# A change to a kernel

A Trainium2 kernel in raw Bass. Each change is traced through the code before it is run; then its result is given, and at the end why.

## The inputs

From the reference program:

~~~python
kernel_name = 'mk_dlrm_tower_d1_rec_r8_147a77'
~~~

The reference program's inputs, by name, type and shape:

~~~text
dense_ctx: float32 [512, 16]
ids: int32 [512, 16]
tbl_0: float32 [1250, 256]
tbl_1: float32 [1250, 256]
tbl_2: float32 [12500, 256]
tbl_3: float32 [1000, 256]
tbl_4: float32 [12500, 256]
tbl_5: float32 [1250, 256]
tbl_6: float32 [12500, 256]
tbl_7: float32 [1000, 256]
tbl_8: float32 [1250, 256]
tbl_9: float32 [1250, 256]
tbl_10: float32 [1250, 256]
tbl_11: float32 [12500, 256]
tbl_12: float32 [12500, 256]
tbl_13: float32 [1250, 256]
tbl_14: float32 [12500, 256]
tbl_15: float32 [12500, 256]
W_top1: float32 [64, 512]
b_top1: float32 [512]
W_top2: float32 [512, 256]
b_top2: float32 [256]
W_top3: float32 [256, 1]
L0_rec_Ws: float32 [3, 16, 256]
L0_rec_bs: float32 [3, 16]
~~~

## The kernel

This version passes the check below.

~~~python
from contextlib import ExitStack
import numpy as np
import concourse.bass as bass
from concourse import mybir
F32 = mybir.dt.float32
I32 = mybir.dt.int32
ACT = mybir.ActivationFunctionType
ALU = mybir.AluOpType
AX = mybir.AxisListType
B, F, E = 512, 16, 256
P = 128
GB = P // F
NT = 4
TR = P // NT
UB = NT * GB
UC = UB * F
NU = B // UB
NV = 4
EC = E // P
PAIRS = F * (F - 1) // 2
QB = GB // 2
YC = QB * PAIRS
NS = NU + 1
H1, H2 = 512, 256
HC1, HC2 = H1 // P, H2 // P
VOCAB = [1250, 1250, 12500, 1000, 12500, 1250, 12500, 1000, 1250, 1250, 1250, 12500, 12500, 1250,
         12500, 12500]
FIRST_PAIR = {8: 0, 4: 64, 2: 96, 1: 112}
POOL_RECT = (5, 8)
POOL_ENDS = {0: (2, 8), 1: (3, 8), 2: (5, 8), NU - 2: (8, 8), NU - 1: (8, 8)}
ACT_SHARES = [GB, GB - 1, GB, GB - 1]
ACT_SHARE = {NU - 5: 7, NU - 4: 6, NU - 3: 4, NU - 2: 3, NU - 1: 5, NU: 2}
ROWS = 80
MLP = [(0, 8), (8, 5), (13, 3)]
MLP_RESULTS = (1, HC1, HC2, 1)
MLP_ORDER = [(0, 0), (1, 0), (0, 1), (0, 2), (1, 1), (0, 3), (1, 2), (1, 3),
             (2, 0), (2, 1), (2, 2), (2, 3)]
def pool_rect(n):
    return POOL_ENDS.get(n, POOL_RECT) if isinstance(n, int) else POOL_RECT
def dve_rects(n):
    a, b = pool_rect(n)
    left = [(8, a, 8, 0, 8)] if a < 8 else []
    left += [(8, 0, a, b, 8)] if b < 8 else []
    return [(4, 0, 4, 0, 4)], [(1, 0, 1, 0, 1)], left, [(2, 0, 2, 0, 2)]
def mlp_done(k, phase):
    return sum(MLP_RESULTS[p] for _, p in MLP_ORDER[:MLP_ORDER.index((k, phase))])
def act_share(s, slot=None):
    return ACT_SHARES[slot] if slot is not None else ACT_SHARE.get(s, ACT_SHARES[s % NV])
def dve_sums(s):
    return sum(act_share(k) < GB for k in range(s))
def build(nc, table, ids, vocab, ident, mask_g, mask_j, spread0, spread1, sel, w0, w1a, w2a, w2b, bias,
          w1, b1, w2, b2, w3, dense, out):
    ctx = ExitStack()
    with ctx:
        def sb(name, shape, dt=F32):
            return ctx.enter_context(nc.sbuf_tensor(name, shape, dt))
        def pb(name, shape):
            return ctx.enter_context(nc.psum_tensor(name, shape, F32))
        def sem(name):
            return ctx.enter_context(nc.semaphore(name))
        ids_sb = sb("ids_sb", [P, B // GB], I32)
        vocab_sb = sb("vocab_sb", [P, 3])
        idf = sb("idf", [P, B // GB])
        idneg = sb("idneg", [P, B // GB])
        idx = sb("idx", [P, B // GB], I32)
        X = sb("X", [P, NV, NT, E])
        XT = sb("XT", [P, NV, EC, UC])
        XX = sb("XX", [P, 2, EC, UC])
        PR = sb("PR", [P, 2, EC, UB, PAIRS])
        U = sb("U", [P, NS, GB, F])
        terms0 = sb("terms0", [P, NU, GB, F + 1])
        z0 = sb("z0", [P, NU * GB])
        zl = sb("zl", [P, NS + 1, GB])
        zl_cols = zl[:].rearrange("q s b -> q (s b)")
        zx = [sb(f"zx{k}", [P, GB, F]) for k in range(2)]
        prod = sb("prod", [P, GB, F, F])
        zeros = sb("zeros", [P, F * F])
        ident_sb = sb("ident_sb", [P, P])
        mask_g_sb = sb("mask_g_sb", [P, F])
        mask_j_sb = sb("mask_j_sb", [P, NT])
        spread_sb = [sb(f"spread{k}_sb", [P, P]) for k in range(2)]
        sel_sb = sb("sel_sb", [P, 4, ROWS])
        w0_sb = sb("w0_sb", [P, EC, TR])
        w1a_sb = sb("w1a_sb", [P, EC, TR])
        w2a_sb = sb("w2a_sb", [P, EC, TR])
        w2b_sb = sb("w2b_sb", [P, EC, TR])
        bias_sb = sb("bias_sb", [P, 3])
        bias2 = sb("bias2", [P, 1])
        w1_sb = sb("w1_sb", [P, H1])
        b1_sb = sb("b1_sb", [P, HC1])
        w2_sb = sb("w2_sb", [P, HC1, H2])
        b2_sb = sb("b2_sb", [P, HC2])
        w3_sb = sb("w3_sb", [P, HC2])
        zj = sb("zj", [P, 3, B])
        H = sb("H", [P, B])
        h1 = sb("h1", [P, HC1, B])
        h2 = sb("h2", [P, HC2, B])
        y_sb = sb("y_sb", [1, B])
        T = pb("T", [P, 2, EC, UC])
        Y = pb("Y", [P, 2, 512])
        YD = pb("YD", [P, 512])
        ZB = pb("ZB", [P, 512])
        zb = ZB[:, 0:GB * F].rearrange("q (b g) -> q b g", b=GB)
        mask_g_ps = ZB[:, GB * F:GB * F + F]
        ids_in = sem("ids_in")
        consts_in = sem("consts_in")
        weights_in = sem("weights_in")
        dense_in = sem("dense_in")
        index_ready = sem("index_ready")
        dve_step = sem("dve_step")
        bias2_ready = sem("bias2_ready")
        first_rows = [sem(f"first_rows{g}") for g in range(NT)]
        gathered = [sem(f"gathered{v}") for v in range(NV)]
        half_transposed = sem("half_transposed")
        half_ready = sem("half_ready")
        transposed = sem("transposed")
        xt_ready = sem("xt_ready")
        xx_ready = sem("xx_ready")
        dve_products = sem("dve_products")
        pool_products = sem("pool_products")
        yd_ready = sem("yd_ready")
        yd_read = sem("yd_read")
        y_ready = sem("y_ready")
        y_summed = sem("y_summed")
        mask_ready = sem("mask_ready")
        z0_ready = sem("z0_ready")
        zx_ready = sem("zx_ready")
        zb_ready = sem("zb_ready")
        prod_ready = sem("prod_ready")
        tail_prod = sem("tail_prod")
        act_summed = sem("act_summed")
        dve_summed = sem("dve_summed")
        zj_ready = sem("zj_ready")
        h_cleared = sem("h_cleared")
        mlp_psum = sem("mlp_psum")
        mlp_sbuf = sem("mlp_sbuf")
        stored = sem("stored")
        def wait(eng, s, value):
            if not isinstance(value, int) or value > 0:
                eng.wait_ge(s, value)
        def steps(engine, body):
            for v in range(NV):
                body(0, v)
            with engine.Fori(1, NU // NV - 1) as i:
                for v in range(NV):
                    body(i, v)
            for v in range(NV):
                body(NU // NV - 1, v)
        def mlp_psum_tiles(k, phase):
            w = MLP[k][1] * UB
            def split(tiles, n):
                return [tiles[c * len(tiles) // n][:, c % (n // len(tiles)) * w:
                                                   (c % (n // len(tiles)) + 1) * w]
                        for c in range(n)], True
            if k == 0:
                tiles = [([T[0:ROWS, 0, 0, 0:w]], False), split([T[:, 0, 0, :], T[:, 0, 1, :]], HC1),
                         ([T[:, 1, c, 0:w] for c in range(HC2)], False),
                         ([Y[0:1, 0, 0:w]], False)]
            elif k == 1:
                tiles = [([T[0:ROWS, 1, 0, 0:w]], False), split([T[:, 0, 0, :], T[:, 0, 1, :]], HC1),
                         split([T[:, 1, 0, :]], HC2), ([T[0:1, 0, 0, 0:w]], False)]
            else:
                tiles = [([ZB[0:ROWS, 0:w]], False),
                         ([Y[:, 0, 0:w], Y[:, 1, 0:w], T[:, 0, 0, 0:w], T[:, 0, 1, 0:w]], False),
                         ([T[:, 1, c, 0:w] for c in range(HC2)], False), ([YD[0:1, 0:w]], False)]
            return tiles[phase]
        def samples_of(s):
            return QB if isinstance(s, int) and s == NU else GB
        def stage_bias(s):
            return bias_sb[:, 2:3] if isinstance(s, int) and s == NU else bias_sb[:, 1:2]
        def slot_of(n, v):
            return None if isinstance(n, int) else (v - 2) % NV
        def rows_of(v, i):
            return 16 * NT * (i + 1 - (v == 0))
        def before(n, limit):
            return not isinstance(n, int) or n < limit
        def after(n, limit):
            return not isinstance(n, int) or n >= limit
        block = ctx.enter_context(nc.Block())
        @block.sync
        def _(sp):
            sp.dma_start(ids_sb[:], ids).then_inc(ids_in, 16)
            sp.dma_start(vocab_sb[:], vocab).then_inc(ids_in, 16)
            for tile, src in ((ident_sb, ident), (w0_sb, w0), (w1a_sb, w1a), (w2a_sb, w2a), (w2b_sb, w2b),
                              (bias_sb, bias), (mask_g_sb, mask_g), (mask_j_sb, mask_j),
                              (spread_sb[0], spread0), (spread_sb[1], spread1)):
                sp.dma_start(tile[:], src).then_inc(consts_in, 16)
            for tile, src in ((sel_sb, sel), (w1_sb, w1), (b1_sb, b1), (w2_sb, w2), (b2_sb, b2),
                              (w3_sb, w3)):
                sp.dma_start(tile[:], src).then_inc(weights_in, 16)
            sp.wait_ge(h_cleared, 1)
            sp.dma_start(H[96:96 + F, :], dense).then_inc(dense_in, 16)
            sp.wait_ge(mlp_sbuf, mlp_done(2, 3) + 1)
            sp.dma_start(out, y_sb[:]).then_inc(stored, 16)
            sp.wait_ge(stored, 16)
        HALF = UC // 2
        first_T = [T[:, 0, :, 0:HALF], Y[:, :, 0:HALF]]
        def multiply(eng, out, x0, x1, rect):
            h, f0, f1, g0, g1 = rect
            first = FIRST_PAIR[h]
            out = out[:, :, first:first + F // 2 * h].rearrange("q n (k f g) -> q n k f g", f=h,
                                                                g=h)
            if (f0, f1, g0, g1) == (0, h, 0, h):
                out = out.rearrange("q n k f g -> q n k (f g)")
            else:
                out = out[:, :, 0, f0:f1, g0:g1]
            x0 = x0.rearrange("q (n f x) -> q n f x", f=2 * h, x=1)[:, :, f0:f1, :]
            x1 = x1.rearrange("q (n x g) -> q n x g", g=2 * h, x=1)[:, :, :, h + g0:h + g1]
            shape = [P, x0.shape[1], f1 - f0, g1 - g0]
            return eng.tensor_tensor(out, x0.broadcast_to(shape), x1.broadcast_to(shape), ALU.mult)
        def multiply_unit(eng, v, rect):
            x = XT[:, v, :, :].rearrange("q c n -> q (c n)")
            x0 = x if eng is nc.gpsimd else T[:, v % 2, :, :].rearrange("q c n -> q (c n)")
            return multiply(eng, PR[:, v % 2, :, :, :].rearrange("q c b s -> q (c b) s"), x0, x,
                            rect)
        def multiply_half(half, c, rect):
            return multiply(nc.vector, PR[:, 0, c, half * UB // 2:(half + 1) * UB // 2, :],
                            first_T[half][:, c, :], XT[:, 0, c, half * HALF:(half + 1) * HALF],
                            rect)
        @block.gpsimd
        def _(pool):
            pool.wait_ge(index_ready, 1)
            def gather(n):
                wait(pool, transposed, n - NV + 1)
                wait(pool, gathered[n % NV], rows_of(n % NV, n // NV - 1))
                for g in range(NT):
                    pool.indirect_dma_start(
                        out=X[:, n % NV, g, :], out_offset=None, in_=table,
                        in_offset=bass.IndirectOffsetOnAxis(
                            ap=idx[:, NT * n + g:NT * n + g + 1], axis=0),
                    ).then_inc(gathered[n % NV] if n else first_rows[g], 16)
            gather(0)
            gather(1)
            gather(2)
            for n in range(NU):
                pool.wait_ge(xt_ready, n + 1)
                wait(pool, y_ready, 2 * (n - 1))
                a, b = pool_rect(n)
                multiply_unit(nc.gpsimd, n % NV, (8, 0, a, 0, b)).then_inc(pool_products, 1)
                if 1 <= n < NU - 2:
                    gather(n + 2)
        @block.scalar
        def _(act):
            def fill(n, v):
                act.wait_ge(transposed, n + 1)
                wait(act, dve_products, n - NV + 1)
                wait(act, pool_products, n - NV + 1)
                wait(act, yd_ready, n - NV + 2)
                act.activation(XT[:, v, :, :], T[:, v % 2, :, :], ACT.Copy).then_inc(xt_ready, 1)
            def square(n, v):
                act.wait_ge(xt_ready, n + 1)
                wait(act, yd_ready, n - 1)
                act.activation(XX[:, v % 2, :, :], XT[:, v, :, :], ACT.Square)\
                    .then_inc(xx_ready, 1)
            def read_yd(n):
                act.wait_ge(yd_ready, n + 1)
                act.activation(terms0[:, bass.ds(n, 1), :, 0:F], YD[:, 0:P], ACT.Relu,
                               bias=bias_sb[:, 0:1]).then_inc(yd_read, 1)
                act.activation(U[:, bass.ds(n, 1), :, :], YD[:, P:2 * P], ACT.Copy)\
                    .then_inc(yd_read, 1)
            def sum_y(n):
                for r in range(2):
                    act.wait_ge(y_ready, 2 * n + r + 1)
                    for b in range(QB):
                        y = Y[:, r, b * PAIRS:(b + 1) * PAIRS]
                        last = act.activation(
                            y, y, ACT.Relu, bias=bias2[:], scale=2.0,
                            accum_out=terms0[:, bass.ds(n, 1), r * QB + b, F:F + 1])
                last.then_inc(y_summed, 1)
            def sum_prod(s, slot=None):
                for b in range(act_share(s, slot)):
                    q = prod[:, b, :, :]
                    last = act.activation(q, q, ACT.Relu, bias=stage_bias(s),
                                          accum_out=zl[:, bass.ds(s + 1, 1), b:b + 1])
                last.then_inc(act_summed, 1)
            def mlp(k, phase):
                psum, whole = mlp_psum_tiles(k, phase)
                u0, nu = MLP[k]
                cols = slice(u0 * UB, (u0 + nu) * UB)
                size = MLP_RESULTS[phase]
                for c in range(size):
                    act.wait_ge(mlp_psum, mlp_done(k, phase) + (size if whole else c + 1))
                    if phase == 0:
                        ins = act.activation(H[0:ROWS, cols], psum[c], ACT.Copy)
                    elif phase == 1:
                        ins = act.activation(h1[:, c, cols], psum[c], ACT.Relu,
                                             bias=b1_sb[:, c:c + 1])
                    elif phase == 2:
                        ins = act.activation(h2[:, c, cols], psum[c], ACT.Relu,
                                             bias=b2_sb[:, c:c + 1])
                    else:
                        ins = act.activation(y_sb[:, cols], psum[c], ACT.Copy)
                    ins.then_inc(mlp_sbuf, 1)
            for h, filled, copied in ((0, half_transposed, half_ready), (1, transposed, xt_ready)):
                act.wait_ge(filled, 1)
                act.activation(XT[:, 0, :, h * HALF:(h + 1) * HALF], first_T[h], ACT.Copy)\
                    .then_inc(copied, 1)
            square(0, 0)
            act.wait_ge(consts_in, 16 * 10)
            act.wait_ge(bias2_ready, 1)
            def step(i, v):
                n = NV * i + v
                if before(n, NU - 1):
                    fill(n + 1, (v + 1) % NV)
                if after(n, 1):
                    read_yd(n - 1)
                if before(n, NU - 1):
                    square(n + 1, (v + 1) % NV)
                if after(n, 1):
                    sum_y(n - 1)
                if isinstance(n, int) and n == NU - 1:
                    act.wait_ge(weights_in, 16 * 6)
                    mlp(0, 0)
                if after(n, 2):
                    act.wait_ge(prod_ready, n - 1)
                    sum_prod(n - 2, slot_of(n, v))
            steps(nc.scalar, step)
            read_yd(NU - 1)
            sum_y(NU - 1)
            act.wait_ge(yd_ready, NU + 1)
            act.activation(U[:, NU, 0:QB, :], YD[:, P:P + QB * F], ACT.Copy).then_inc(yd_read, 1)
            mlp(1, 0)
            act.wait_ge(prod_ready, NU - 1)
            sum_prod(NU - 2)
            mlp(0, 1)
            act.wait_ge(tail_prod, 1)
            sum_prod(NU - 1)
            mlp(0, 2)
            mlp(1, 1)
            act.wait_ge(tail_prod, 2)
            sum_prod(NU)
            mlp(0, 3)
            mlp(1, 2)
            mlp(1, 3)
            for phase in range(4):
                mlp(2, phase)
        @block.vector
        def _(dve):
            chain = [0]
            def link(ins):
                chain[0] += 1
                ins.then_inc(dve_step, 1)
                dve.wait_ge(dve_step, chain[0])
            dve.wait_ge(ids_in, 32)
            link(dve.tensor_scalar(idneg[:], ids_sb[:], 0.0, vocab_sb[:, 0:1], ALU.is_lt, ALU.mult))
            link(dve.tensor_tensor(idf[:], ids_sb[:], idneg[:], ALU.add))
            link(dve.tensor_scalar(idneg[:], idf[:], 0.0, vocab_sb[:, 1:2], ALU.max, ALU.min))
            dve.tensor_scalar(idx[:], idneg[:], vocab_sb[:, 2:3], None, ALU.add)\
                .then_inc(index_ready, 1)
            dve.memset(H[:], 0.0).then_inc(h_cleared, 1)
            link(dve.memset(zeros[:], 0.0))
            link(dve.memset(zl[:, 0, :], 0.0))
            dve.wait_ge(consts_in, 16 * 10)
            dve.tensor_scalar(bias2[:], bias_sb[:, 0:1], 2.0, None, ALU.mult)\
                .then_inc(bias2_ready, 1)
            def spread(dst, src):
                dve.tensor_tensor(dst[:], src.broadcast_to([P, GB, F]),
                                  mask_g_ps.rearrange("q (x g) -> q x g", x=1)
                                  .broadcast_to([P, GB, F]), ALU.mult).then_inc(zx_ready, 1)
            def sum_z0(s):
                dve.wait_ge(yd_read, 2 * s + 2)
                dve.wait_ge(y_summed, s + 1)
                dve.tensor_reduce(z0[:, bass.ds(s * GB, GB)],
                                  terms0[:, bass.ds(s, 1), :, :], axis=AX.X, op=ALU.add)\
                    .then_inc(z0_ready, 1)
            def spread_z0(s):
                wait(dve, zb_ready, s)
                dve.wait_ge(z0_ready, s + 1)
                spread(zx[0], z0[:, bass.ds(s * GB, GB)].rearrange("q (b x) -> q b x", x=1))
            def wait_zl(s, i=None, v=None):
                wait(dve, act_summed, s)
                if isinstance(s, int):
                    wait(dve, dve_summed, dve_sums(s))
                else:
                    first = dve_sums(NV + v - 2)
                    each = sum(share < GB for share in ACT_SHARES)
                    dve.wait_ge(dve_summed, each * i + (first - each))
            def spread_zl(s, i=None, v=None):
                wait_zl(s, i, v)
                spread(zx[1], zl[:, bass.ds(s, 1), :].rearrange("q x b -> q b x"))
            def outer(s, b0, b1):
                nb = b1 - b0
                return dve.tensor_tensor(
                    prod[:, b0:b1, :, :],
                    U[:, bass.ds(s, 1), b0:b1, :].rearrange("q x b f -> q b f x")
                    .broadcast_to([P, nb, F, F]),
                    zb[:, b0:b1, :].rearrange("q b (x g) -> q b x g", x=1)
                    .broadcast_to([P, nb, F, F]), ALU.mult)
            def sum_prod(s, slot=None):
                dve.wait_ge(prod_ready, s + 1)
                for b in range(act_share(s, slot), samples_of(s)):
                    q = prod[:, b, :, :].rearrange("q f g -> q (f g)")
                    last = dve.scalar_tensor_tensor(
                        out=q, in0=q, scalar=stage_bias(s), in1=zeros[:], op0=ALU.add,
                        op1=ALU.max, accum_out=zl_cols[:, bass.ds((s + 1) * GB + b, 1)])
                last.then_inc(dve_summed, 1)
            def spread_all(k, l):
                u0, nu = MLP[k]
                nu -= l == 2 and u0 + nu == NU
                src = z0[:, u0 * GB:(u0 + nu) * GB] if l == 0 else \
                    zl[:, u0 + l:u0 + l + nu, :].rearrange("q s b -> q (s b)")
                dve.tensor_tensor(
                    zj[:, l, u0 * UB:(u0 + nu) * UB].rearrange("q (n j b) -> q n j b", n=nu, j=NT),
                    src.rearrange("q (n x b) -> q n x b", n=nu, x=1).broadcast_to([P, nu, NT, GB]),
                    mask_j_sb[:].rearrange("q (x j y) -> q x j y", x=1, y=1)
                    .broadcast_to([P, nu, NT, GB]), ALU.mult).then_inc(zj_ready, 1)
            def spread_last():
                dve.tensor_tensor(
                    zj[:, 2, (NU - 1) * UB:].rearrange("q (j h b) -> q j h b", j=NT, h=2),
                    zl[:, NS, 0:QB].rearrange("q (x y b) -> q x y b", x=1, y=1)
                    .broadcast_to([P, NT, 2, QB]),
                    mask_j_sb[:].rearrange("q (j x y) -> q j x y", x=1, y=1)
                    .broadcast_to([P, NT, 2, QB]), ALU.mult).then_inc(zj_ready, 1)
            def products(v, rects):
                for rect in rects:
                    last = multiply_unit(nc.vector, v, rect)
                return last
            def step(i, v):
                n = NV * i + v
                if isinstance(n, int) and n == 0:
                    for h, copied in ((0, half_ready), (1, xt_ready)):
                        dve.wait_ge(copied, 1)
                        for c in range(EC):
                            for rect in sum(dve_rects(0), []):
                                last = multiply_half(h, c, rect)
                    last.then_inc(dve_products, 1)
                    return
                dve.wait_ge(xt_ready, n + 1)
                wait(dve, y_ready, 2 * (n - 1))
                if isinstance(n, int) and n == NU - NV:
                    for l in range(3):
                        spread_all(0, l)
                rects = dve_rects(n)
                products(v, rects[0])
                if after(n, 2):
                    sum_z0(n - 2)
                products(v, rects[1])
                if after(n, 2):
                    spread_z0(n - 2)
                    spread_zl(n - 2, i, v)
                if rects[2]:
                    products(v, rects[2])
                if after(n, 2):
                    dve.wait_ge(zb_ready, n - 1)
                    outer(n - 2, 0, GB).then_inc(prod_ready, 1)
                products(v, rects[3]).then_inc(dve_products, 1)
                if after(n, 2) and act_share(n - 2, slot_of(n, v)) < GB:
                    sum_prod(n - 2, slot_of(n, v))
            dve.wait_ge(mask_ready, 1)
            steps(nc.vector, step)
            sum_z0(NU - 2)
            spread_z0(NU - 2)
            spread_zl(NU - 2)
            for l in range(3):
                spread_all(1, l)
            dve.wait_ge(zb_ready, NU - 1)
            outer(NU - 2, 0, GB).then_inc(prod_ready, 1)
            sum_prod(NU - 2)
            for s in range(NU - 1, NS):
                if s < NU:
                    sum_z0(s)
                spread_zl(s)
                if s < NU:
                    spread_z0(s)
                else:
                    dve.wait_ge(yd_read, 2 * NU + 1)
                if s == NU:
                    for l in range(3):
                        spread_all(2, l)
                dve.wait_ge(zb_ready, s + 1)
                outer(s, 0, act_share(s)).then_inc(tail_prod, 1)
                outer(s, act_share(s), samples_of(s)).then_inc(prod_ready, 1)
                sum_prod(s)
            wait_zl(NS)
            spread_last()
        @block.tensor
        def _(pe):
            def transpose(n, i, v):
                pe.wait_ge(gathered[v], rows_of(v, i))
                wait(pe, xt_ready, n - 1)
                wait(pe, dve_products, n - 1)
                for j in range(NT):
                    for c in range(EC):
                        last = pe.transpose(T[:, v % 2, c, j * P:(j + 1) * P],
                                            X[:, v, j, c * P:(c + 1) * P], ident_sb[:])
                last.then_inc(transposed, 1)
            def small(cols, terms):
                terms = [(w, s, c) for w, s in terms for c in range(EC)]
                for k, (w, s, c) in enumerate(terms):
                    for j in range(NT):
                        last = pe.matmul(YD[TR * j:TR * j + TR, cols:cols + P], w[:, c, :],
                                         s[:, c, j * P:(j + 1) * P], start=k == 0,
                                         stop=k == len(terms) - 1)
                return last
            def squares_and_u(n, v):
                pe.wait_ge(xt_ready, n + 1)
                pe.wait_ge(xx_ready, n + 1)
                wait(pe, yd_read, 2 * n)
                small(0, [(w0_sb, XX[:, v % 2, :, :])])
                terms = [(w1a_sb, XT[:, v, :, :])]
                if after(n, 1):
                    terms.append((w2a_sb, XT[:, (v - 1) % NV, :, :]))
                small(P, terms).then_inc(yd_ready, 1)
            def contract(n, parity, banks=range(2)):
                pe.wait_ge(dve_products, n + 1)
                pe.wait_ge(pool_products, n + 1)
                wait(pe, y_summed, n)
                for r in banks:
                    for c in range(EC):
                        for j in range(NT):
                            b = GB * j + QB * r
                            last = pe.matmul(
                                Y[TR * j:TR * j + TR, r, 0:YC], w0_sb[:, c, :],
                                PR[:, parity, c, b:b + QB, :].rearrange("q b s -> q (b s)"),
                                start=c == 0, stop=c == EC - 1)
                    last.then_inc(y_ready, 1)
            def last_u():
                terms = [(w, c, b) for c in range(EC) for w, b in ((w2b_sb, 0), (w2a_sb, QB))]
                for k, (w, c, b) in enumerate(terms):
                    for j in range(NT):
                        first = j * P + b * F
                        last = pe.matmul(YD[TR * j:TR * j + TR, P:P + QB * F], w[:, c, :],
                                         XT[:, NV - 1, c, first:first + QB * F], start=k == 0,
                                         stop=k == len(terms) - 1)
                last.then_inc(yd_ready, 1)
            def spread_last_rows():
                pe.wait_ge(zx_ready, 2 * NU + 1)
                pe.wait_ge(prod_ready, NU)
                for k in range(2):
                    last = pe.matmul(zb[:, 0:QB, :], spread_sb[k][:],
                                     zx[1][:, QB * k:QB * (k + 1), :], start=k == 0, stop=k == 1)
                last.then_inc(zb_ready, 1)
            def spread_rows(s, layers):
                pe.wait_ge(zx_ready, 2 * s + len(layers))
                wait(pe, prod_ready, s)
                for k in layers:
                    last = pe.matmul(zb, spread_sb[k][:], zx[k][:],
                                     start=k == layers[0], stop=k == layers[-1])
                last.then_inc(zb_ready, 1)
            def mlp(k, phase):
                psum, _ = mlp_psum_tiles(k, phase)
                u0, nu = MLP[k]
                cols = slice(u0 * UB, (u0 + nu) * UB)
                if phase == 0:
                    ends = u0 + nu == NU
                    for l in range(3):
                        pe.wait_ge(zj_ready, 3 * k + l + 1)
                        n = (nu - (ends and l == 2)) * UB
                        last = pe.matmul(psum[0][:, 0:n], sel_sb[:, l, :],
                                         zj[:, l, u0 * UB:u0 * UB + n], start=l == 0,
                                         stop=l == 2 and not ends)
                    if ends:
                        pe.wait_ge(zj_ready, 3 * k + 4)
                        out_h = psum[0][:, (nu - 1) * UB:].rearrange("q (j h b) -> q j h b", j=NT,
                                                                     h=2)
                        in_h = zj[:, 2, (NU - 1) * UB:].rearrange("q (j h b) -> q j h b", j=NT, h=2)
                        for h, k_sel in ((0, 3), (1, 2)):
                            last = pe.matmul(out_h[:, :, h, :], sel_sb[:, k_sel, :],
                                             in_h[:, :, h, :], start=False, stop=h == 1)
                    last.then_inc(mlp_psum, 1)
                elif phase == 1:
                    pe.wait_ge(mlp_sbuf, mlp_done(k, 0) + 1)
                    for c in range(HC1):
                        pe.matmul(psum[c], w1_sb[:, c * P:(c + 1) * P], H[:, cols], start=True,
                                  stop=True).then_inc(mlp_psum, 1)
                elif phase == 2:
                    for c in range(HC2):
                        for q in range(HC1):
                            pe.wait_ge(mlp_sbuf, mlp_done(k, 1) + q + 1)
                            last = pe.matmul(psum[c], w2_sb[:, q, c * P:(c + 1) * P],
                                             h1[:, q, cols], start=q == 0, stop=q == HC1 - 1)
                        last.then_inc(mlp_psum, 1)
                else:
                    for c in range(HC2):
                        pe.wait_ge(mlp_sbuf, mlp_done(k, 2) + c + 1)
                        last = pe.matmul(psum[0], w3_sb[:, c:c + 1], h2[:, c, cols], start=c == 0,
                                         stop=c == HC2 - 1)
                    last.then_inc(mlp_psum, 1)
            pe.wait_ge(consts_in, 16 * 10)
            pe.matmul(mask_g_ps, ident_sb[:], mask_g_sb[:], start=True, stop=True)\
                .then_inc(mask_ready, 1)
            for h, filled in enumerate((half_transposed, transposed)):
                for j in range(NT // 2):
                    g = NT // 2 * h + j
                    pe.wait_ge(first_rows[g], 16)
                    for c in range(EC):
                        last = pe.transpose(first_T[h][:, c, j * P:(j + 1) * P],
                                            X[:, 0, g, c * P:(c + 1) * P], ident_sb[:])
                last.then_inc(filled, 1)
            transpose(1, 0, 1)
            def step(i, v):
                n = NV * i + v
                if after(n, 1) and before(n, NU - 1):
                    transpose(n + 1, i + (v + 1) // NV, (v + 1) % NV)
                if isinstance(n, int) and n == NU - 1:
                    pe.wait_ge(weights_in, 16 * 6)
                    pe.wait_ge(dense_in, 16)
                    pe.wait_ge(dve_products, NU - 1)
                    mlp(0, 0)
                if isinstance(n, int) and n == 2:
                    spread_rows(0, [0, 1])
                if after(n, 1):
                    contract(n - 1, (v - 1) % 2, [0])
                if after(n, 3):
                    spread_rows(n - 2, [0, 1])
                if after(n, 1):
                    contract(n - 1, (v - 1) % 2, [1])
                squares_and_u(n, v)
            steps(nc.tensor, step)
            contract(NU - 1, 1, [0])
            spread_rows(NU - 2, [0, 1])
            contract(NU - 1, 1, [1])
            wait(pe, yd_read, 2 * NU)
            last_u()
            mlp(1, 0)
            mlp(0, 1)
            spread_rows(NU - 1, [0, 1])
            mlp(0, 2)
            mlp(1, 1)
            spread_last_rows()
            mlp(0, 3)
            mlp(1, 2)
            mlp(1, 3)
            pe.wait_ge(prod_ready, NS)
            for phase in range(4):
                mlp(2, phase)
def layout(inputs):
    f32 = np.float32
    a = {k: np.asarray(v) for k, v in inputs.items()}
    p = np.arange(P)
    first = np.concatenate([[0], np.cumsum(VOCAB)[:-1]])
    vocab = np.stack([np.tile(v, GB) for v in (np.array(VOCAB), np.array(VOCAB) - 1, first)],
                     axis=1).astype(f32)
    def halves(low, high):
        w = np.zeros((EC, P, TR), f32)
        for at, l in ((0, low), (F, high)):
            if l is not None:
                w[:, :, at:at + F] = a["L0_rec_Ws"][l].T.reshape(EC, P, F)
        return w.transpose(1, 0, 2)
    row, tile = p % TR, p // TR
    same = tile[:, None] == tile[None, :]
    low = row < F
    sel = np.zeros((P, 4, ROWS), f32)
    for at, l, rows in ((0, 0, low), (1, 1, low), (2, 2, ~low), (3, 2, low)):
        sel[p[rows], at, 32 * l + row[rows] % F] = 1
    bs = a["L0_rec_bs"]
    w1 = np.zeros((P, H1), f32)
    for l in range(4):
        w1[32 * l:32 * l + F] = a["W_top1"][F * l:F * l + F]
    return {
        "table": np.concatenate([a[f"tbl_{f}"] for f in range(F)], axis=0),
        "ids": a["ids"].reshape(B // GB, P).T, "vocab": vocab,
        "ident": np.eye(P, dtype=f32),
        "mask_g": (row[:, None] % F == np.arange(F)).astype(f32),
        "mask_j": (tile[:, None] == np.arange(NT)).astype(f32),
        "spread0": (same & low[:, None] & low[None, :]).astype(f32),
        "spread1": (same & low[:, None] & ~low[None, :]).astype(f32),
        "sel": sel,
        "w0": halves(0, 0), "w1a": halves(1, None), "w2a": halves(None, 2),
        "w2b": halves(2, None),
        "bias": np.stack([np.tile(np.concatenate([bs[l], bs[h]]), NT)
                          for l, h in ((0, 0), (1, 2), (2, 2))], axis=1),
        "w1": w1, "b1": a["b_top1"].reshape(H1 // P, P).T,
        "w2": a["W_top2"].reshape(H1 // P, P, H2).transpose(1, 0, 2),
        "b2": a["b_top2"].reshape(H2 // P, P).T,
        "w3": a["W_top3"].reshape(H2 // P, P).T,
        "dense": a["dense_ctx"].T,
    }
def kernel(**inputs):
    import concourse.bacc as bacc
    from concourse.bass_utils import run_bass_kernel_spmd
    nc = bacc.Bacc("TRN2", target_bir_lowering=False, num_devices=1)
    arrays, args = {}, {}
    for name, v in layout(inputs).items():
        v = np.ascontiguousarray(v)
        arrays[f"in_{name}"] = v
        args[name] = nc.dram_tensor(f"in_{name}", v.shape, mybir.dt.from_np(v.dtype),
                                    kind="ExternalInput").ap()
    out = nc.dram_tensor("out_0", (1, B), F32, kind="ExternalOutput").ap()
    build(nc, out=out, **args)
    r = run_bass_kernel_spmd(nc, [arrays], core_ids=[0])
    return r.results[0]["out_0"].reshape(B, 1)
~~~

## The check

Each version is built for the chip and then run in the instruction-level simulator with its race detector on. The run must end, and the outputs must be finite and agree with the reference within bounds. A version can fail by a data race, a semaphore race, a deadlock, NaN or inf, wrong values, a read of memory that it has not written, or a refusal by the build. The simulator fills memory that was never written with NaN and refuses most reads of bytes that still belong to an earlier tile.

## Change 1, to the kernel above

~~~diff
--- before.py
+++ after.py
@@ -33,7 +33,7 @@
 ROWS = 80
 MLP = [(0, 8), (8, 5), (13, 3)]
 MLP_RESULTS = (1, HC1, HC2, 1)
-MLP_ORDER = [(0, 0), (1, 0), (0, 1), (0, 2), (1, 1), (0, 3), (1, 2), (1, 3),
+MLP_ORDER = [(0, 0), (0, 1), (1, 0), (0, 2), (1, 1), (0, 3), (1, 2), (1, 3),
              (2, 0), (2, 1), (2, 2), (2, 3)]
 def pool_rect(n):
     return POOL_ENDS.get(n, POOL_RECT) if isinstance(n, int) else POOL_RECT
@@ -41,7 +41,8 @@
     a, b = pool_rect(n)
     left = [(8, a, 8, 0, 8)] if a < 8 else []
     left += [(8, 0, a, b, 8)] if b < 8 else []
-    return [(4, 0, 4, 0, 4)], [(1, 0, 1, 0, 1)], left, [(2, 0, 2, 0, 2)]
+    quarter = [(2, 0, 2, 0, 2)]
+    return ([(4, 0, 4, 0, 4)], [(1, 0, 1, 0, 1)]) + ((left, quarter) if left else (quarter, []))
 def mlp_done(k, phase):
     return sum(MLP_RESULTS[p] for _, p in MLP_ORDER[:MLP_ORDER.index((k, phase))])
 def act_share(s, slot=None):
@@ -157,7 +158,7 @@
                          ([T[:, 1, c, 0:w] for c in range(HC2)], False),
                          ([Y[0:1, 0, 0:w]], False)]
             elif k == 1:
-                tiles = [([T[0:ROWS, 1, 0, 0:w]], False), split([T[:, 0, 0, :], T[:, 0, 1, :]], HC1),
+                tiles = [([T[0:ROWS, 1, 1, 0:w]], False), split([T[:, 0, 0, :], T[:, 0, 1, :]], HC1),
                          split([T[:, 1, 0, :]], HC2), ([T[0:1, 0, 0, 0:w]], False)]
             else:
                 tiles = [([ZB[0:ROWS, 0:w]], False),
@@ -314,6 +315,8 @@
                 if after(n, 2):
                     act.wait_ge(prod_ready, n - 1)
                     sum_prod(n - 2, slot_of(n, v))
+                if isinstance(n, int) and n == NU - 1:
+                    mlp(0, 1)
             steps(nc.scalar, step)
             read_yd(NU - 1)
             sum_y(NU - 1)
@@ -322,14 +325,13 @@
             mlp(1, 0)
             act.wait_ge(prod_ready, NU - 1)
             sum_prod(NU - 2)
-            mlp(0, 1)
+            mlp(0, 2)
             act.wait_ge(tail_prod, 1)
             sum_prod(NU - 1)
-            mlp(0, 2)
             mlp(1, 1)
+            mlp(0, 3)
             act.wait_ge(tail_prod, 2)
             sum_prod(NU)
-            mlp(0, 3)
             mlp(1, 2)
             mlp(1, 3)
             for phase in range(4):
@@ -438,12 +440,14 @@
                 if after(n, 2):
                     spread_z0(n - 2)
                     spread_zl(n - 2, i, v)
-                if rects[2]:
-                    products(v, rects[2])
+                last = products(v, rects[2])
+                if not rects[3]:
+                    last.then_inc(dve_products, 1)
                 if after(n, 2):
                     dve.wait_ge(zb_ready, n - 1)
                     outer(n - 2, 0, GB).then_inc(prod_ready, 1)
-                products(v, rects[3]).then_inc(dve_products, 1)
+                if rects[3]:
+                    products(v, rects[3]).then_inc(dve_products, 1)
                 if after(n, 2) and act_share(n - 2, slot_of(n, v)) < GB:
                     sum_prod(n - 2, slot_of(n, v))
             dve.wait_ge(mask_ready, 1)
@@ -537,7 +541,7 @@
                     last = pe.matmul(zb, spread_sb[k][:], zx[k][:],
                                      start=k == layers[0], stop=k == layers[-1])
                 last.then_inc(zb_ready, 1)
-            def mlp(k, phase):
+            def mlp(k, phase, chunks=range(HC2)):
                 psum, _ = mlp_psum_tiles(k, phase)
                 u0, nu = MLP[k]
                 cols = slice(u0 * UB, (u0 + nu) * UB)
@@ -564,7 +568,7 @@
                         pe.matmul(psum[c], w1_sb[:, c * P:(c + 1) * P], H[:, cols], start=True,
                                   stop=True).then_inc(mlp_psum, 1)
                 elif phase == 2:
-                    for c in range(HC2):
+                    for c in chunks:
                         for q in range(HC1):
                             pe.wait_ge(mlp_sbuf, mlp_done(k, 1) + q + 1)
                             last = pe.matmul(psum[c], w2_sb[:, q, c * P:(c + 1) * P],
@@ -601,6 +605,8 @@
                     spread_rows(0, [0, 1])
                 if after(n, 1):
                     contract(n - 1, (v - 1) % 2, [0])
+                if isinstance(n, int) and n == NU - 1:
+                    mlp(0, 1)
                 if after(n, 3):
                     spread_rows(n - 2, [0, 1])
                 if after(n, 1):
@@ -613,12 +619,13 @@
             wait(pe, yd_read, 2 * NU)
             last_u()
             mlp(1, 0)
-            mlp(0, 1)
+            mlp(0, 2, [0])
             spread_rows(NU - 1, [0, 1])
-            mlp(0, 2)
+            pe.wait_ge(mlp_sbuf, mlp_done(1, 0) + 1)
+            mlp(0, 2, [1])
             mlp(1, 1)
+            mlp(0, 3)
             spread_last_rows()
-            mlp(0, 3)
             mlp(1, 2)
             mlp(1, 3)
             pe.wait_ge(prod_ready, NS)
~~~

### Trace

1. The hunks in order.
- `MLP_ORDER`: (0,1) now precedes (1,0). This alters every `mlp_done` value used on `mlp_psum` and `mlp_sbuf`.
- `dve_rects`: the last two lists become (left, quarter), or (quarter, []) when `left` is empty.
- `mlp_psum_tiles`: mlp(1,0) moves from bank T[1,0] to bank T[1,1].
- ACT `step`: mlp(0,1) is added at the end of n = 15. In the ACT tail, mlp(0,1) leaves, mlp(0,2) goes before `tail_prod` 1, and mlp(0,3) goes before `tail_prod` 2.
- DVE `step`: the `dve_products` increment sits before `outer` when `rects[3]` is empty.
- PE `mlp`: gains `chunks`, used by phase 2.
- PE `step`: mlp(0,1) is added between contract bank 0 and `spread_rows` at n = 15.
- PE tail: mlp(0,2) is split around `spread_rows(NU - 1)`, with a new wait on `mlp_sbuf`. mlp(0,3) moves before `spread_last_rows`.

2. Constants: NU = 16, UB = 32, HC1 = 4, HC2 = 2. The new `mlp_done` values are (0,0) 0, (0,1) 1, (1,0) 5, (0,2) 6, (1,1) 8, (0,3) 12, (1,2) 13, (1,3) 15, (2,0) 16.
ACT's mlp sequence is (0,0), (0,1), (1,0), (0,2), (1,1), (0,3), (1,2), (1,3). PE's is the same with (0,2) in two pieces and nothing of another phase's mlp between them. Both match the table, so the counts name the right results.

3. `dve_rects`. Does `sum(dve_rects(0), [])` still work? The result is a tuple of two lists plus a tuple of two lists, so it is four lists, and the sum is one flat list. For n = 0, `left` is [(8,2,8,0,8)], so the quarter is fourth. For a register n, `pool_rect` is (5,8), and `left` is again present. Only n = 14 and n = 15 have (8,8), giving `rects[2]` = quarter and `rects[3]` = [].

4. Does the early `dve_products` increment cover all of DVE's products at n = 14? The rectangles of 4, 1 and 2 have all been issued by then, and the pool has the whole of 8. VectorE is a strict FIFO, and the increment rides on the last multiply. Exactly one increment is made per step: `if not rects[3]` and `if rects[3]` exclude each other. `last` is defined, because `rects[2]` is never empty. The product set and the count stay intact.

5. `products(v, rects[2])` without the old guard: for all n the list has at least one rectangle, so the `return last` is bound.

6. Now the new mlp(0,1) on PE. At n = 15 (i = 3, v = 3, an int in the last `steps` group) PE issues:
- wait `weights_in` 96, `dense_in` 16, `dve_products` 15, then mlp(0,0);
- contract(14, 0, [0]);
- mlp(0,1);
- spread_rows(13);
- contract(14, 0, [1]);
- squares_and_u(15).
mlp(0,0) needs `zj_ready` 1 to 3, which DVE raises at n = NU - NV = 12. It is satisfied, and it puts `mlp_psum` at 1.

7. contract(14, [0]) needs `dve_products` 15, `pool_products` 15 and `y_summed` 14. ACT's sum_y(13), in step 14, gives the last. The increment `last.then_inc(y_ready, 1)` stands inside `for r in banks`, so one call with one bank gives one. Units 0 to 13 gave 28, so after this bank `y_ready` is 29.

8. mlp(0,1) on PE opens with `pe.wait_ge(mlp_sbuf, mlp_done(k, 0) + 1)`, which is `mlp_sbuf` >= 1. Who raises `mlp_sbuf` to 1? Only `ins.then_inc(mlp_sbuf, 1)` in ACT's `mlp`, and the first such call is mlp(0,0). Is anything in front of that call on ACT dependent on PE's later work?

9. ACT's step at n = 15: `fill` and `square` are skipped, since before(15, 15) is false. Then read_yd(14) waits `yd_ready` 15, which PE's squares_and_u(14) supplied. Then comes sum_y(14), then `weights_in`, then mlp(0,0).
sum_y(14) runs `act.wait_ge(y_ready, 2 * n + r + 1)` for r = 0 and 1: values 29 and 30. The 29 passes after step 7. The 30 needs the second bank of unit 14, contract(14, 0, [1]).

10. That second bank is issued on PE after mlp(0,1), whose wait is for `mlp_sbuf` 1. PE's sequencer takes its stream in order, and a blocked `wait_ge` lets no later matmul go. So PE waits for ACT's mlp(0,0), ACT waits at `y_ready` 30 before reaching mlp(0,0), and 30 comes only from PE's stream behind the blocked wait. The cycle has no timing in it: every schedule reaches it.
In the former order, the only PE mlp at n = 15 was mlp(0,0), with no `mlp_sbuf` wait, so bank 1 was free to follow.

11. Could another engine give `y_ready` or `mlp_sbuf`? Neither `@block.vector` nor `@block.gpsimd` increments them, and sync only waits on `mlp_sbuf`. The cycle is not broken.

12. Does a fault come before this point? mlp(0,0) writes T[0,0] after `dve_products` 15, so DVE has finished reading T's parity 0 for unit 14. ACT's fill(14) reads the same T parity and was followed by `xt_ready` 15, on which DVE's unit 14 waited. The early increment at unit 14 frees only products, T and PR, and `outer` touches none of those. No race is seen here.

13. The remaining places, briefly. mlp(1,0) in T[1,1] comes after contract(15), whose `dve_products` 16 closes DVE's reads of parity 1. mlp(0,2,[0]) goes to T[1,0], a different bank, and reads h1 after `mlp_sbuf` 2 to 5. mlp(0,2,[1]) goes to T[1,1] after `pe.wait_ge(mlp_sbuf, mlp_done(1, 0) + 1)` = 6, when ACT has copied the mlp(1,0) tile.
mlp(1,1) overwrites T[0,0] and T[0,1] after `mlp_sbuf` 6, which is past the four reads of mlp(0,1). mlp(0,3) writes Y bank 0 after ACT's sum_y(15), which precedes mlp(1,0). mlp(1,2) writes T[1,0], where 2 × 160 = 320 columns fit, after `mlp_sbuf` 8. These would be in order if they were reached.

14. Weighing: the one fault found is the cycle of steps 8 to 10, certain and met at n = 15. The forecast is that PE stops at `mlp_sbuf` >= 1 and ACT at `y_ready` >= 30, with DVE, sync and the output store left waiting behind them, so the run never ends.

Verdict before the run: it deadlocks (chance of passing: 2 in 100).

### Result

The version deadlocked.

~~~text
DeadlockException: Deadlock detected!
simulate(): machine quiescent with 34 timeline(s) still parked — deadlock:
  core 0 I-1109: parked on SemWait { wait: SyncWait { sync_type: semaphore, id: 124, ant_name: Some("y_ready"), wait_mode: sem_ge_imm, wait_value: Some(30), wait_reg: None }, receive_overhead_ns: 8 }
  core 0 I-1550: parked on SemWait { wait: SyncWait { sync_type: semaphore, id: 129, ant_name: Some("zb_ready"), wait_mode: sem_ge_imm, wait_value: Some(14), wait_reg: None }, receive_overhead_ns: 7 }
[cut]
~~~

## Trying a fix

Steps 8 to 10 found this fault: `y_ready` parked at 30 is ACT's `sum_y(14)`. `zb_ready` at 14 is DVE's `outer(13)`, starved by `spread_rows(13)` behind the same blocked PE `mlp(0, 1)`. PE must issue both before that call; other parked waits are cut.

~~~diff
--- before.py
+++ after.py
@@ -606,10 +606,10 @@
                 if after(n, 1):
                     contract(n - 1, (v - 1) % 2, [0])
-                if isinstance(n, int) and n == NU - 1:
-                    mlp(0, 1)
                 if after(n, 3):
                     spread_rows(n - 2, [0, 1])
                 if after(n, 1):
                     contract(n - 1, (v - 1) % 2, [1])
+                if isinstance(n, int) and n == NU - 1:
+                    mlp(0, 1)
                 squares_and_u(n, v)
             steps(nc.tensor, step)
~~~

With bank 1 issued first, `y_ready` reaches 30, ACT runs `mlp(0, 0)`, and `mlp_sbuf` 1 frees PE's `mlp(0, 1)`. `spread_rows(13)` gives `zb_ready` 14, so DVE also goes on. The order of mlp calls and every `mlp_done` count stay as they were. `squares_and_u(15)` now follows, and `yd_read` 30 precedes ACT's `mlp(0, 0)`, so no new cycle appears. The risk left is a race in the reordered tail, hidden until now; its bank reuse recounts as ordered. Chance of passing: 90 in 100.

The patched version passed the check.

The run confirms that moving PE's `mlp(0, 1)` behind the second bank cures the cycle; the patched version was not run on a chip. "PE must issue both before that call" is false: `contract(n - 1, (v - 1) % 2, [1])` in front is enough, and `spread_rows(13)` could follow `mlp(0, 1)`. The patch gives up the call's place between the two banks but keeps it within n = 15. No run tested the other hunks alone.

## Why change 1 failed

The rule comes from the code: each engine takes its own stream in order, so a wait must not stand before the work that feeds it. Before the change, PE's `mlp(0, 1)` stood in the tail, behind both banks of unit 14, so the rule held. A chip would hang too (not run), because the cycle is in the program's own waits and the Trainium skill's page on debugging hangs lists unsatisfiable semaphore waits as a cause.

The trace in hindsight. Step 10 decided it, using the values of steps 7 to 9, and the message bears it out. The `zb_ready` wait fits step 14, which left DVE waiting.

Step 1 is false where it says that the new `MLP_ORDER` alters every `mlp_done` value: only (0,1), from 2 to 1, and (1,0), from 1 to 5, change. The `mlp_done` values of step 2 hold on a recount. The split of mlp(0,2), the early `dve_products` increment and the move to T[1,1], closed in steps 4, 12 and 13, also stand in the patched version. Its pass is consistent with those closings in the simulator, and no second fault showed behind the first.

To carry over. When a call containing a semaphore wait is hoisted earlier on one engine, follow the engine that must raise that semaphore back from its increment. Check that none of its earlier waits needs work which the first engine issues after the hoisted call.
